# A change to a kernel

A Trainium2 kernel in Tile for eight cores. Each change is traced through the code before it is run; then its result is given, and at the end why.

## The inputs

From the reference program:

~~~python
kernel_name = 'mk_seq_preln_d1_jaxref_r4_11a00e'
~~~

The reference program's inputs, by name, type and shape, before any split over the cores:

~~~text
L0_attn_x: bfloat16 [2, 2048, 1024]
L0_attn_Wq_d: bfloat16 [1024, 12]
L0_attn_bq_d: bfloat16 [12]
L0_attn_W_qk: bfloat16 [12, 128]
L0_attn_b_qk: bfloat16 [128]
L0_attn_Wkv_d: bfloat16 [1024, 4]
L0_attn_bkv_d: bfloat16 [4]
L0_attn_Wv_u: bfloat16 [4, 1024]
L0_attn_bv_u: bfloat16 [1024]
L0_attn_Wo: bfloat16 [1024, 1024]
L0_attn_bo: bfloat16 [1024]
L0_ffn_lora_A: bfloat16 [8, 16, 1024]
L0_ffn_lora_B: bfloat16 [8, 1024, 16]
L0_ffn_W: bfloat16 [1024, 1024]
L0_ffn_bias: bfloat16 [1024]
L0_ffn_lora_weights: bfloat16 [8]
~~~

## The kernel

This version passes the check below.

~~~python
from contextlib import ExitStack
import numpy as np
import ml_dtypes
import concourse.bass as bass
from concourse import mybir
F32 = mybir.dt.float32
BF = mybir.dt.bfloat16
I16 = mybir.dt.int16
I32 = mybir.dt.int32
AF = mybir.ActivationFunctionType
OP = mybir.AluOpType
AX = mybir.AxisListType
ALPHA, GAMMA, FIT = 0.50390625, 0.25, 0.7535041
SAFE_SCORE = 70.0
ALL = [list(range(8))]
CORES = ("core_a", "core_b", "hbm")
bf = ml_dtypes.bfloat16
def input_shard_spec():
    return {
        "L0_attn_x": ("core_a", ("core_b", "hbm"), None),
        "L0_ffn_W": (None, CORES),
        "L0_ffn_lora_A": (None, None, CORES),
    }
def _constants():
    shift = round(-128.0 * np.log2(FIT) * 4) / 4
    c1 = np.zeros((128, 428), np.float32)
    c1[:, 0:128] = np.eye(128)
    selk = c1[0:5, 128:256]
    for j in range(4):
        for l in range(4):
            selk[1 + l, 32 * j + l] = 0.5 if j < 3 else 64.0
        selk[0, 32 * j + 4] = 1.0 if j < 3 else 184.0
    selk[0, 96 + 5] = 16256.0
    selk[0, 96 + 6] = 0.6640625
    selk[0, 96 + 7] = shift
    for l in range(4):
        c1[l, 256 + l] = 2.0
    c1[4, 260:288] = 1.0
    for g in range(1, 4):
        c1[0:13, 300 + 32 * g : 313 + 32 * g] = np.eye(13)
    c1 = c1.astype(bf)
    f = np.zeros((128, 5), np.float32)
    f[:, 0] = 1.0
    f[96:100, 0] = 1.0 / np.log(2.0)
    for h in range(4):
        f[32 * h : 32 * h + 32, 1 + h] = 1.0
    c1[:, 288:298] = f.view(np.uint16).view(bf)
    wqc = np.zeros((128, 8, 4, 32), np.float32)
    for g in range(1, 4):
        wqc[32 * g + 12, :, :, 5] = 1.0
        wqc[32 * g + 12, :, :, 7] = 1.0
    pair = np.tile(np.eye(64, dtype=np.float32) / 1024, (2, 2))
    return c1[:, 0:128].copy(), c1[:, 128:].copy(), wqc.reshape(128, 1024).astype(bf), pair
def kernel(tc, ins, outs):
    nc = tc.nc
    PE, ACT, DVE, POOL = nc.tensor, nc.scalar, nc.vector, nc.gpsimd
    c0_np, c1_np, wqc_np, pair_np = _constants()
    c_0 = nc.inline_tensor(c0_np, name="c_0")
    c_1 = nc.inline_tensor(c1_np, name="c_1")
    c_wq = nc.inline_tensor(wqc_np, name="c_wq")
    c_pair = nc.inline_tensor(pair_np, name="c_pair")
    x_d = ins["L0_attn_x"].rearrange("a s d -> (a s) d")
    out_d = outs[0].rearrange("b s d -> (b s) d").rearrange("(c t p) (h f) -> t h p c f", c=8, t=8, p=64, h=2)
    with ExitStack() as es:
        cp = es.enter_context(tc.tile_pool(name="const", bufs=1))
        wk = es.enter_context(tc.tile_pool(name="work", bufs=2))
        ps = es.enter_context(tc.tile_pool(name="ps", bufs=1, space=bass.MemoryType.PSUM))
        es.enter_context(tc.manual_schedule())
        def bank(tag, dt=F32, n=1, bufs=1):
            w = 512 * n * (1 if dt == F32 else 2)
            return ps.tile([128, w], dt, tag=tag, bufs=bufs, name="ps" + tag)
        def psA(dt=F32):
            return bank("A", dt, 2, 2)
        def psD(dt=F32):
            return bank("D", dt, 1, 2)
        def psV(dt=F32):
            return bank("V", dt)
        def psE(dt=F32):
            return bank("E", dt)
        ACT.preload_act_table_set("natural_log_exp_and_others")
        bsel = nc.tensor.partition_id() // 4
        x_sb = [cp.tile([128, 1024], BF, name=f"x{t}") for t in range(4)]
        ident_t = cp.tile([128, 128], BF, name="ident")
        ident = ident_t[:]
        c1 = cp.tile([128, 300], BF, name="c1")
        selk = c1[0:5, 0:128]
        selv = c1[0:32, 128:160]
        repl = c1[0:13, 172:300]
        qsc = c1[:, 160:162].bitcast(F32)
        maskb = c1[:, 162:170].bitcast(F32)
        wd = cp.tile([128, 8, 18], BF, name="wd")
        bd = cp.tile([128, 17], BF, name="bd")
        wqk = cp.tile([13, 128], BF, name="wqk")
        wq = cp.tile([128, 8, 4, 32], BF, name="wq")
        POOL.memset(wd[:, :, 12:13], 0.0)
        POOL.memset(wd[:, :, 17:18], 1.0 / 1024)
        POOL.memset(bd[:, 12:13], 1.0)
        nc.sync.dma_start(out=ident_t[:], in_=c_0[:, :])
        ACT.dma_start(out=x_sb[0][:], in_=x_d[0:128, :])
        nc.sync.dma_start(out=wd[:, :, 0:12], in_=ins["L0_attn_Wq_d"].rearrange("(p c) n -> p c n", p=128))
        ACT.dma_start(out=wd[:, :, 13:17], in_=ins["L0_attn_Wkv_d"].rearrange("(p c) n -> p c n", p=128))
        nc.sync.dma_start(out=x_sb[1][:], in_=x_d[128:256, :])
        nc.sync.dma_start(out=x_sb[2][:], in_=x_d[256:384, :])
        nc.sync.dma_start(out=x_sb[3][:], in_=x_d[384:512, :])
        nc.sync.dma_start(out=c1[:], in_=c_1[:, :])
        nc.sync.dma_start(out=bd[:, 0:12], in_=ins["L0_attn_bq_d"][None, :].broadcast_to([128, 12]))
        nc.sync.dma_start(out=bd[:, 13:17], in_=ins["L0_attn_bkv_d"][None, :].broadcast_to([128, 4]))
        nc.sync.dma_start(out=wqk[0:12, :], in_=ins["L0_attn_W_qk"][:, :])
        nc.sync.dma_start(out=wqk[12:13, :], in_=ins["L0_attn_b_qk"][None, :])
        nc.sync.dma_start(out=wq[:].rearrange("k h j r -> k (h j r)"), in_=c_wq[:, :])
        eps = cp.tile([128, 1], F32, name="eps")
        POOL.memset(eps[:], 1e-5)
        onesd = cp.tile([128, 128], BF, name="onesd")
        POOL.memset(onesd[:], 1.0 / 1024)
        wdc = cp.tile([128, 8, 18], BF, name="wdc")
        POOL.memset(wdc[:, :, 17:18], 1.0 / 1024)
        cb = cp.tile([128, 4, 128], BF, name="cb")
        POOL.memset(cb[:], 0.0)
        ones = cp.tile([128, 128], BF, name="ones")
        POOL.memset(ones[:], 1.0)
        ss = cp.tile([128, 4], F32, name="ss")
        junk = cp.tile([128, 1024], BF, name="junk")
        xT = [wk.tile([128, 8, 128], BF, name="xT", tag="P", bufs=13) for t in range(4)]
        pm = psE()
        cps = psV()
        def down(t):
            for c in range(8):
                PE.matmul(cps[:, t * 32 : t * 32 + 18], xT[t][:, c, :], wdc[:, c, :], start=(c == 0), stop=(c == 7))
        for t in range(4):
            tr = (psD, psD, psA, psA)[t](BF)
            xv = x_sb[t][:].rearrange("p (k c) -> p c k", c=8)
            for c in range(8):
                PE.transpose(tr[:, c * 128 : (c + 1) * 128], xv[:, c, :], ident)
            if t == 0:
                for c in range(8):
                    PE.matmul(pm[:, 0:17], onesd[:], wd[:, c, 0:17], start=(c == 0), stop=(c == 7))
            ACT.activation(junk[:], x_sb[t][:], AF.Square, accum_out=ss[:, t : t + 1])
            DVE.tensor_copy(xT[t][:].rearrange("p c t -> p (c t)"), tr[:, 0:1024])
            if t == 0:
                DVE.tensor_tensor(wdc[:, :, 0:17], wd[:, :, 0:17],
                                  pm[:, None, 0:17].broadcast_to([128, 8, 17]), OP.subtract)
            if t >= 2:
                down(t - 2)
        down(2)
        down(3)
        pw = psE()
        PE.matmul(pw[:, 0:128], repl, wqk[:], start=True, stop=True)
        wsq = cp.tile([13, 128], BF, name="wsq")
        POOL.tensor_tensor(wsq[:], wqk[:], wqk[:], OP.mult)
        for a in range(2):
            ACT.copy(wq[:, a * 4 : a * 4 + 4, :, 0:4],
                     pw[:, 0:128].rearrange("k (a j b l) -> k a b j l", a=2, j=4, b=4)[:, a])
        cv = cps[:, 0:128].rearrange("p (t n) -> p t n", t=4)
        mm = cp.tile([128, 4], F32, name="mm")
        mu = cp.tile([128, 4], F32, name="mu")
        var = cp.tile([128, 4], F32, name="var")
        r1 = cp.tile([128, 4], F32, name="r1")
        cf = cp.tile([128, 4, 17], F32, name="cf")
        DVE.tensor_copy(mu[:], cv[:, :, 17])
        DVE.tensor_tensor(mm[:], mu[:], mu[:], OP.mult)
        DVE.scalar_tensor_tensor(var[:], ss[:], 1.0 / 1024, mm[:], OP.mult, OP.subtract)
        ACT.activation(r1[:], var[:], AF.Ln, bias=eps[:])
        ACT.activation(r1[:], r1[:], AF.Exp, scale=-0.5)
        DVE.tensor_tensor(cf[:], cv[:, :, 0:17], r1[:, :, None].broadcast_to([128, 4, 17]), OP.mult)
        DVE.tensor_tensor(cb[:, :, 0:5], cf[:, :, 12:17], bd[:, None, 12:17].broadcast_to([128, 4, 5]), OP.add)
        DVE.tensor_tensor(cb[:, :, 32:128].rearrange("p t (g n) -> p t g n", g=3)[:, :, :, 0:13],
                          cf[:, :, None, 0:13].broadcast_to([128, 4, 3, 13]),
                          bd[:, None, None, 0:13].broadcast_to([128, 4, 3, 13]), OP.add)
        pq = psD(BF)
        for t in range(4):
            PE.transpose(pq[:, t * 128 : (t + 1) * 128], cb[:, t, :], ident)
        cq = cp.tile([128, 512], BF, name="cq")
        DVE.tensor_copy(cq[:], pq[:, 0:512])
        kall = cp.tile([5, 8, 512], BF, name="kall")
        with tc.collective(replica_groups=ALL, shared_outs=[kall[:]], sems=1) as cc:
            (recv,) = cc.sems
            cc.remote_dma_broadcast_einops(kall[:], cq[0:5, :], remote_sem=recv, repeat="R p f -> S p R f")
            cc.wait_inc(recv, 16, acquire=[kall[:]])
        qf = cp.tile([128, 8, 512], BF, name="qf")
        def q_mm(dsts):
            for hb in range(8):
                for g, (tt, dst) in enumerate(dsts):
                    r = slice(32 + 32 * g, 45 + 32 * g)
                    PE.matmul(dst[:, hb * 64 : (hb + 1) * 64], wq[r, hb, :, :].rearrange("k j r -> k (j r)"),
                              cq[r, tt * 64 : (tt + 1) * 64], start=(hb == 0), stop=(hb == 7), skip_group_check=True)
        qa, qb = psA(), psA()
        qd, qd2, qe, qv_ = psD(), psD(), psE(), psV()
        q_mm([(0, qa[:, 0:512]), (1, qa[:, 512:1024]), (4, qd)])
        q_mm([(2, qb[:, 0:512]), (3, qb[:, 512:1024]), (5, qd2)])
        ACT.activation(qf[:, 0:2, :].rearrange("p a f -> p (a f)"), qa[:], AF.Copy, scale=qsc)
        ACT.activation(qf[:, 2:4, :].rearrange("p a f -> p (a f)"), qb[:], AF.Copy, scale=qsc)
        sqc = cp.tile([128, 4, 45], F32, name="sqc")
        nr = cp.tile([128, 2, 4], F32, name="nr")
        nrm = cp.tile([128, 2], BF, name="nrm")
        DVE.tensor_tensor(sqc[:], cb[:, :, 0:45], cb[:, :, 0:45], OP.mult)
        DVE.tensor_reduce(nr[:, 0, :], sqc[:, :, 32:45], AX.X, OP.add)
        DVE.tensor_reduce(nr[:, 1, :], sqc[:, :, 1:5], AX.X, OP.add)
        DVE.tensor_reduce(nrm[:], nr[:], AX.X, OP.max)
        PE.matmul(qe[0:1, 0:128], ones[0:13, 0:1], wsq[:], start=True, stop=True)
        for s in range(2):
            PE.matmul(qe[0:1, 128 + s * 128 : 256 + s * 128], nrm[:, s : s + 1], ident, start=True, stop=True)
        sm = cp.tile([1, 8], F32, name="sm")
        wn = cp.tile([1, 32], F32, name="wn")
        DVE.tensor_scalar(qf[:, 4, :], qd[:], qsc, None, OP.mult)
        DVE.tensor_reduce(sm[:, 0:2], qe[0:1, 128:384].rearrange("p (s f) -> p s f", s=2), AX.X, OP.max)
        kn = cp.tile([1, 2], BF, name="kn")
        DVE.tensor_copy(kn[:], sm[:, 1:2].broadcast_to([1, 2]))
        knall = cp.tile([1, 8, 2], BF, name="knall")
        with tc.collective(replica_groups=ALL, shared_outs=[knall[:]], sems=1) as cc:
            (recv2,) = cc.sems
            cc.remote_dma_broadcast_einops(knall[:], kn[:], remote_sem=recv2, repeat="R p f -> S p R f")
            cc.wait_inc(recv2, 16, acquire=[knall[:]])
        kf = cp.tile([128, 2048], BF, name="kf")
        ka, kb = psA(), psA()
        for g in range(4):
            PE.matmul((ka, kb)[g // 2][:, (g % 2) * 512 : (g % 2) * 512 + 512], selk,
                      kall[:, bass.ds(bsel * 4 + g, 1), :], start=True, stop=True)
        qe2 = psD()
        q_mm([(6, qe2), (7, qv_)])
        ACT.copy(kf[:, 0:512], ka[:, 0:512])
        DVE.tensor_copy(kf[:, 512:1024], ka[:, 512:1024])
        ACT.copy(kf[:, 1024:1536], kb[:, 0:512])
        DVE.tensor_copy(kf[:, 1536:2048], kb[:, 512:1024])
        DVE.tensor_reduce(wn[:], qe[0:1, 0:128].rearrange("p (h l) -> p h l", l=4), AX.X, OP.add)
        DVE.tensor_reduce(sm[:, 2:3], wn[:], AX.X, OP.max)
        DVE.tensor_tensor(sm[:, 3:4], sm[:, 2:3], sm[:, 0:1], OP.mult)
        flag = cp.tile([1, 1], I32, name="flag")
        DVE.tensor_reduce(sm[:, 4:5], knall[:].rearrange("p r f -> p (r f)"), AX.X, OP.max)
        DVE.tensor_scalar(flag[:], sm[:, 4:5], sm[:, 3:4], 4.0 * SAFE_SCORE * SAFE_SCORE, OP.mult, OP.is_gt)
        ACT.activation(qf[:, 7, :], qv_[:], AF.Copy, scale=qsc)
        ACT.activation(qf[:, 6, :], qe2[:], AF.Copy, scale=qsc)
        DVE.tensor_scalar(qf[:, 5, :], qd2[:], qsc, None, OP.mult)
        need = nc.values_load(flag[:], min_val=0, max_val=1)
        with tc.If(need):
            qall = qf[:].rearrange("p a f -> p (a f)")
            with tc.For_i(0, 64) as i:
                qs = wk.tile([128, 64], BF, name="qs")
                DVE.tensor_copy(qs[:], qall[:, bass.ds(i * 64, 64)])
                mx = wk.tile([64, 4, 4], F32, name="mx")
                for j in range(4):
                    rows = slice(32 * j, 32 * j + 4)
                    for g in range(2):
                        pa = psA()
                        for s in range(2):
                            PE.matmul(pa[0:64, s * 512 : (s + 1) * 512], qs[rows, :],
                                      kf[rows, (2 * g + s) * 512 : (2 * g + s + 1) * 512], start=True, stop=True)
                        DVE.tensor_reduce(mx[:, j, g : g + 1], pa[0:64, :], AX.X, OP.max)
                    DVE.tensor_tensor(mx[:, j, 2:3], mx[:, j, 0:1], mx[:, j, 1:2], OP.max)
                z4 = wk.tile([64, 128], BF, name="z4")
                DVE.memset(z4[:], 0.0)
                DVE.tensor_scalar(z4[:, 4:128:32], mx[:, :, 2], -1.0, None, OP.mult)
                DVE.tensor_scalar(z4[:, 100:101], mx[:, 3, 2:3], -np.log(2.0) / 128, None, OP.mult)
                DVE.tensor_copy(z4[:, 102:103], z4[:, 100:101])
                pd = psD()
                PE.matmul(pd[:, 0:64], z4[:], ident[0:64, 0:64], start=True, stop=True)
                DVE.tensor_tensor(qall[:, bass.ds(i * 64, 64)], qs[:], pd[:, 0:64], OP.add)
        v_act = cp.tile([128, 16, 32], BF, name="v_act")
        v_al = cp.tile([128, 16, 32], BF, name="v_al")
        v_ga = cp.tile([128, 16, 32], BF, name="v_ga")
        def v_feat():
            pv = psE()
            for c in range(16):
                PE.matmul(pv[:, c * 32 : (c + 1) * 32], kf[0:32, c * 128 : (c + 1) * 128], selv,
                          start=(c == 0), stop=(c == 15), skip_group_check=True)
            DVE.tensor_copy(v_act[:].rearrange("p c l -> p (c l)"), pv[:])
            DVE.tensor_scalar(v_al[:], v_act[:], ALPHA, None, OP.mult)
            DVE.tensor_scalar(v_ga[:], v_act[:], GAMMA, None, OP.mult)
        w_sb = cp.tile([128, 8, 128], BF, name="w_sb")
        a_sb = cp.tile([128, 128], BF, name="a_sb")
        coefb = cp.tile([128, 1], BF, name="coefb")
        b_sb = cp.tile([128, 8, 128], BF, name="b_sb")
        wo_sb = cp.tile([128, 8, 1024], BF, name="wo_sb")
        wv_sb = cp.tile([4, 1024], BF, name="wv_sb")
        bv_sb = cp.tile([128, 8], BF, name="bv_sb")
        bo_sb = cp.tile([1, 1024], BF, name="bo_sb")
        fb = cp.tile([128, 512], BF, name="fb")
        x2 = cp.tile([128, 8, 512], BF, name="x2")
        pair = cp.tile([128, 128], F32, name="pair")
        POOL.tensor_copy(w_sb[0:1, 0, 0:1], knall[0:1, 0, 0:1])
        nc.sync.dma_start(out=w_sb[:], in_=ins["L0_ffn_W"].rearrange("(c p) d -> p c d", p=128))
        nc.sync.dma_start(out=a_sb[:], in_=ins["L0_ffn_lora_A"].rearrange("n r d -> (n r) d"))
        nc.sync.dma_start(out=coefb[:], in_=ins["L0_ffn_lora_weights"][:, None].broadcast_to([8, 16]))
        nc.sync.dma_start(out=b_sb[:], in_=ins["L0_ffn_lora_B"].rearrange("n (p c) r -> p n (c r)", p=128))
        nc.sync.dma_start(out=wv_sb[:], in_=ins["L0_attn_Wv_u"][:, :])
        nc.sync.dma_start(out=wo_sb[:], in_=ins["L0_attn_Wo"].rearrange("(c p) d -> p c d", p=128))
        nc.sync.dma_start(out=bv_sb[:], in_=ins["L0_attn_bv_u"].rearrange("(c p) -> p c", p=128))
        nc.sync.dma_start(out=bo_sb[:], in_=ins["L0_attn_bo"][None, :])
        nc.sync.dma_start(out=pair[:], in_=c_pair[:, :])
        nc.sync.dma_start(out=fb[:], in_=ins["L0_ffn_bias"].rearrange("(h f) -> h f", h=2)[:, None, :].broadcast_to([2, 64, 512]))
        x_h = x_d.rearrange("(t p) (h f) -> h p t f", p=64, h=2)
        for h in range(2):
            nc.sync.dma_start(out=x2[h * 64 : h * 64 + 64], in_=x_h[h])
        bt = cp.tile([128, 1024], BF, name="bt")
        a_s = cp.tile([128, 128], BF, name="a_s")
        wsh = cp.tile([128, 1024], BF, name="wsh")
        weff = cp.tile([128, 8, 1024], BF, name="weff")
        wcomb = cp.tile([128, 1024], BF, name="wcomb")
        browp = cp.tile([128, 2, 512], BF, name="browp")
        bb = cp.tile([128, 512], BF, name="bb")
        bvp = cp.tile([128, 8, 32], BF, name="bvp")
        sel4 = cp.tile([128, 64], BF, name="sel4")
        keep = {}
        def w_bt():
            coef = cp.tile([128, 1], F32, name="coef")
            POOL.tensor_scalar(coef[:], coefb[:], 2.0, None, OP.mult)
            POOL.tensor_scalar(a_s[:], a_sb[:], coef[:], None, OP.mult)
            p = psE(BF)
            for c in range(8):
                PE.transpose(p[:, c * 128 : (c + 1) * 128], b2[:, c, :, :].rearrange("p n r -> p (n r)"), ident)
            DVE.tensor_copy(bt[:].rearrange("k (p c) -> k c p", c=8), p[:].rearrange("k (c p) -> k c p", c=8))
        def w_eff(h):
            p = psE()
            for q in range(4):
                PE.matmul(p[:, q * 128 : (q + 1) * 128], w_sb[:, h * 4 + q, :], ident, start=(q == 0), stop=False,
                          skip_group_check=True)
            PE.matmul(p[:], a_s[:], bt[:, h * 512 : (h + 1) * 512], start=False, stop=True, skip_group_check=True)
            DVE.tensor_copy(wsh[:, h * 512 : (h + 1) * 512], p[:])
        def w_gather():
            with tc.collective(replica_groups=ALL, shared_outs=[weff[:]], sems=1) as cc:
                (recv,) = cc.sems
                cc.remote_dma_broadcast_einops(weff[:], wsh[:], remote_sem=recv, repeat="R p f -> S p R f")
                cc.wait_inc(recv, 16, acquire=[weff[:]])
        def w_vb():
            p = psE(BF)
            for c in range(8):
                PE.transpose(p[:, c * 4 : c * 4 + 4], wv_sb[:, c * 128 : (c + 1) * 128], ident[0:4, 0:4])
            wvt = cp.tile([128, 8, 4], BF, name="wvt")
            DVE.tensor_copy(wvt[:], p[:, 0:32].rearrange("p (c l) -> p c l", c=8))
            for a in range(2):
                w4 = wvb[:, 528 * a : 528 * a + 640].rearrange("p (j s) -> p j s", s=160)
                for h in range(4):
                    POOL.tensor_scalar(w4[:, :, h * 4 : h * 4 + 4], wvt[:, a * 4 : a * 4 + 4, :], maskb[:, h : h + 1],
                                       None, OP.mult)
        def w_comb(h, q):
            if q == 0:
                keep["p"] = psE()
            p = keep["p"]
            for c in range(q * 2, q * 2 + 2):
                PE.matmul(p[:], wvb[:, c * 128 : (c + 1) * 128], wo_sb[:, c, h * 512 : (h + 1) * 512],
                          start=(c == 0), stop=(c == 7))
            if q == 3:
                DVE.tensor_copy(wcomb[:, h * 512 : (h + 1) * 512], p[:])
        def w_brow(h):
            sl = slice(h * 512, (h + 1) * 512)
            p = psE()
            for k in range(2):
                for g in range(4):
                    c = 4 * k + g
                    PE.matmul(p[32 * g : 32 * g + 32, :], bvp[:, c, :], wo_sb[:, c, sl], start=(k == 0),
                              stop=(k == 1 and g > 0), skip_group_check=True)
            PE.matmul(p[0:32, :], ident[0:1, 0:32], bo_sb[:, sl], start=False, stop=True, skip_group_check=True)
            DVE.tensor_copy(browp[:, h, :], p[:])
        def w_bb():
            p = psE()
            for h in range(2):
                PE.matmul(p[h * 64 : h * 64 + 64, :], sel4[:], browp[:, h, :], start=True, stop=True,
                          skip_group_check=True)
            DVE.tensor_copy(bb[:], p[:])
        def w_x2(t):
            POOL.tensor_tensor(x2[:, t, :], x2[:, t, :], bb[:], OP.add)
        b2 = cp.tile([128, 8, 8, 16], BF, name="b2")
        wvb = cp.tile([128, 1168], BF, name="wvb")
        def w_pre():
            POOL.memset(wvb[:], 0.0)
            POOL.memset(bvp[:], 0.0)
            POOL.tensor_copy(bvp[:, :, 0], bv_sb[:])
            POOL.memset(sel4[:], 0.0)
            for g in range(4):
                POOL.memset(sel4[32 * g : 32 * g + 1, :], 1.0)
            POOL.tensor_copy(b2[:].rearrange("p c n r -> p n c r"), b_sb[:].rearrange("p n (c r) -> p n c r", c=8))
        Z = (0, None)
        bg = [Z, (400, v_feat)] + [Z] * 6 + [(0, w_pre)] + [Z] * 3 + [(600, w_bt), Z, Z]
        bg += [(650, lambda: w_eff(0)), Z, (650, lambda: w_eff(1)), Z, (0, w_gather), (300, w_vb), Z, Z]
        for h in range(2):
            bg += [(635, lambda h=h, q=q: w_comb(h, q)) for q in range(4)] + [Z]
        bg += [(900, lambda: w_brow(0)), Z, (900, lambda: w_brow(1)), Z, (372, w_bb), Z, (0, lambda: w_x2(0))]
        def epilogue(t, ctxT):
            x1 = wk.tile([128, 512], BF, name="x1")
            x1c = wk.tile([128, 512], BF, name="x1c")
            xb = wk.tile([128, 512], BF, name="xb")
            x1T = wk.tile([128, 4, 128], BF, name="x1T")
            st = wk.tile([128, 4], F32, name="st")
            osb = wk.tile([128, 512], BF, name="osb")
            gj = wk.tile([128, 512], BF, name="gj")
            def e3():
                p = psE()
                for h in range(2):
                    PE.matmul(p[h * 64 : h * 64 + 64, :], ctxT[:], wcomb[:, h * 512 : (h + 1) * 512],
                              start=True, stop=False, skip_group_check=True)
                DVE.scalar_tensor_tensor(x1[:], p[:], 1.0, x2[:, t, :], OP.mult, OP.add, accum_out=st[:, 0:1])
                POOL.tensor_tensor(xb[:], x1[:], fb[:], OP.add)
            def e4():
                p = psE()
                PE.matmul(p[:, 0:1], pair[:], st[:, 0:1], start=True, stop=True)
                DVE.tensor_scalar(x1c[:], x1[:], p[:, 0:1], None, OP.subtract)
                DVE.tensor_tensor_reduce(gj[:], x1c[:], x1c[:], 1.0, 0.0, OP.mult, OP.add, st[:, 1:2])
                if t < 7:
                    w_x2(t + 1)
            def e4b():
                p = psE(BF)
                for c in range(4):
                    PE.transpose(p[:, c * 128 : (c + 1) * 128], x1c[:, c * 128 : (c + 1) * 128], ident)
                DVE.tensor_copy(x1T[:].rearrange("p c t -> p (c t)"), p[:, 0:512])
            def e6():
                p = psE()
                PE.matmul(p[:, 0:1], pair[:], st[:, 1:2], start=True, stop=True)
                ACT.activation(st[:, 2:3], p[:, 0:1], AF.Ln, bias=eps[:])
                ACT.activation(st[:, 3:4], st[:, 2:3], AF.Exp, scale=-0.5)
            def e7(q):
                if q == 0:
                    keep["f"] = psE()
                p = keep["f"]
                for c in range(q * 2, q * 2 + 2):
                    for h in range(2):
                        PE.matmul(p[h * 64 : h * 64 + 64, :], x1T[:, c % 4, (c // 4) * 64 : (c // 4) * 64 + 64],
                                  weff[:, c, h * 512 : (h + 1) * 512], start=(c == 0), stop=(c == 7),
                                  skip_group_check=True)
                if q == 3:
                    DVE.scalar_tensor_tensor(osb[:], p[:], st[:, 3:4], xb[:], OP.mult, OP.add)
            def e8():
                ev = wk.tile([128, 8, 512], BF, name="ev", bufs=3)
                with tc.collective(replica_groups=ALL, shared_outs=[ev[:]], sems=1) as cc:
                    (recv,) = cc.sems
                    cc.remote_dma_broadcast_einops(ev[:], osb[:], remote_sem=recv, repeat="R p f -> S p R f")
                    cc.wait_inc(recv, 16, acquire=[ev[:]])
                for h in range(2):
                    nc.sync.dma_start(out=out_d[t, h], in_=ev[h * 64 : h * 64 + 64])
            return [Z, Z, (372, e3), Z, (200, e4), Z, (400, e4b), (200, e6), Z] + [
                (635, lambda q=q: e7(q)) for q in range(4)] + [Z, (0, e8)]
        T = 8
        Ps, Ds, V = {}, {}, {}
        cur = {}
        def scores(m):
            tt, s = m // 24, m % 24
            A = psA()
            units = [((2 * s + u) // 3, (2 * s + u) % 3) for u in range(2)]
            for u, (kc, j) in enumerate(units):
                PE.matmul(A[:, u * 512 : (u + 1) * 512], kf[32 * j : 32 * j + 32, kc * 128 : (kc + 1) * 128],
                          qf[32 * j : 32 * j + 32, tt, :], start=True, stop=True)
            for kc in range(16):
                if dstep(tt, kc) == s:
                    D = psD()
                    PE.matmul(D[:], kf[96:128, kc * 128 : (kc + 1) * 128], qf[96:128, tt, :], start=True, stop=True)
                    if kc % 2 == 0:
                        cur["u"] = wk.tile([128, 2, 512], I16, name="u", tag="u", bufs=3)
                    DVE.tensor_scalar(cur["u"][:, kc % 2, :], D[:], 0.0, None, OP.max)
                    if kc % 2 == 1:
                        expd(tt, kc // 2)
            P = wk.tile([128, 1024], BF, name="P", tag="P", bufs=13)
            ACT.activation(P[:], A[:], AF.Exp)
            for u, (kc, j) in enumerate(units):
                Ps[tt, kc, j] = P[:, u * 512 : (u + 1) * 512]
        def dstep(tt, kc):
            return kc * 3 // 2 if tt < T - 1 else kc * 5 // 4
        def expd(tt, q):
            u = cur["u"][:].rearrange("p k f -> p (k f)")
            z = wk.tile([128, 1024], I16, name="z", tag="z", bufs=3)
            e = wk.tile([128, 1024], I16, name="e", tag="e", bufs=6)
            d = wk.tile([128, 1024], BF, name="d", tag="d", bufs=6)
            DVE.tensor_scalar(z[:], u, 127, 0x3F80, OP.bitwise_and, OP.bitwise_or)
            DVE.tensor_scalar(e[:], u, -128, None, OP.bitwise_and)
            POOL.tensor_tensor(d[:], u.bitcast(BF), z[:].bitcast(BF), OP.mult)
            Ds[tt, q] = (e, d)
        def av(tt, kc):
            if kc == 0:
                V[tt] = psV()
            v = V[tt]
            e, d = Ds[tt, kc // 2]
            half = slice((kc % 2) * 512, (kc % 2) * 512 + 512)
            mm = [(3, v_al, e[:].bitcast(BF)[:, half])] + [(j, v_act, Ps[tt, kc, j]) for j in range(3)]
            mm += [(3, v_ga, d[:, half])]
            for i, (j, w, x) in enumerate(mm):
                PE.matmul(v[32 * j : 32 * j + 32, :], w[:, kc, :], x, start=(kc == 0 and i < 4), stop=(kc == 15 and i > 0),
                          skip_group_check=True)
        def finish(tt):
            ctxT = wk.tile([128, 64], BF, name="ctxT")
            vt = wk.tile([128, 16, 32], F32, name="vt")
            rec = wk.tile([128, 16], F32, name="rec")
            ctx = wk.tile([128, 2, 8, 4], BF, name="ctx")
            DVE.transpose(vt[:].rearrange("p c l -> p (c l)"), V[tt][:])
            DVE.reciprocal(rec[:], vt[:, :, 4])
            DVE.tensor_tensor(ctx[:].rearrange("p t h l -> p h t l"),
                              vt[:].rearrange("p (h t) l -> p h t l", t=2)[:, :, :, 0:4],
                              rec[:].rearrange("p (h t) -> p h t", t=2)[:, :, :, None].broadcast_to([128, 8, 2, 4]),
                              OP.mult)
            DVE.transpose(ctxT[:], ctx[:].rearrange("p t h l -> p (t h l)"))
            return ctxT
        N = 24 * T
        queue = []
        for tt in range(T):
            for kc in range(16):
                p = (3 * kc + 2) // 2 + 2
                d = dstep(tt, kc | 1) + 6 + (kc % 2)
                hold = 2 if tt and kc < 2 else 0
                queue.append((tt, kc, 24 * tt + max(p, d) + hold))
        credit = 0
        m = 0
        while m < N or queue or bg:
            if m < N:
                scores(m)
            credit = min(max(credit, -400) + 532, 850)
            while queue and (queue[0][2] <= m or m >= N):
                tt, kc, _ = queue.pop(0)
                av(tt, kc)
                credit -= 635
                if kc == 15:
                    bg += epilogue(tt, finish(tt))
                if m < N:
                    break
            while bg and (bg[0][0] <= credit + 330 + 60 * max(0, len(bg) - 4) or m >= N):
                cost, f = bg.pop(0)
                credit -= cost
                if f:
                    f()
                elif m < N:
                    break
            m += 1
~~~

## The check

Each version is built for the chip and then run in the instruction-level simulator with its race detector on. The run must end, and the outputs must be finite and agree with the reference within bounds. A version can fail by a data race, a semaphore race, a deadlock, NaN or inf, wrong values, a read of memory that it has not written, or a refusal by the build. The simulator fills memory that was never written with NaN and refuses most reads of bytes that still belong to an earlier tile. Tile gives a tile its slot at its first write; tiles of one tag take their slots in the order in which the code first writes them, while other ready work may be reordered; a deadlock over slots is found when the kernel is built.

## Change 1, to the kernel above

~~~diff
--- before.py
+++ after.py
@@ -22,29 +22,29 @@
         "L0_ffn_lora_A": (None, None, CORES),
     }
 def _constants():
-    shift = round(-128.0 * np.log2(FIT) * 4) / 4
-    c1 = np.zeros((128, 428), np.float32)
+    bias = (16256.0 - 128.0 * np.log2(FIT)) * np.log(2.0) / 128.0
+    c1 = np.zeros((128, 312), np.float32)
     c1[:, 0:128] = np.eye(128)
     selk = c1[0:5, 128:256]
     for j in range(4):
         for l in range(4):
-            selk[1 + l, 32 * j + l] = 0.5 if j < 3 else 64.0
-        selk[0, 32 * j + 4] = 1.0 if j < 3 else 184.0
-    selk[0, 96 + 5] = 16256.0
-    selk[0, 96 + 6] = 0.6640625
-    selk[0, 96 + 7] = shift
-    for l in range(4):
-        c1[l, 256 + l] = 2.0
-    c1[4, 260:288] = 1.0
+            selk[1 + l, 32 * j + l] = 0.5
+        selk[0, 32 * j + 4] = 1.0
+        selk[0, 32 * j + 5] = 88.0
+        selk[0, 32 * j + 7] = bias - 88.0
+    for g in range(2):
+        for l in range(4):
+            c1[32 * g + l, 256 + l] = 2.0
+        c1[32 * g + 4, 260:288] = 1.0
+    rep = np.zeros((128, 128), np.float32)
     for g in range(1, 4):
-        c1[0:13, 300 + 32 * g : 313 + 32 * g] = np.eye(13)
-    c1 = c1.astype(bf)
-    f = np.zeros((128, 5), np.float32)
-    f[:, 0] = 1.0
-    f[96:100, 0] = 1.0 / np.log(2.0)
-    for h in range(4):
-        f[32 * h : 32 * h + 32, 1 + h] = 1.0
-    c1[:, 288:298] = f.view(np.uint16).view(bf)
+        rep[0:13, 32 * g : 32 * g + 13] = np.eye(13)
+    f = np.zeros((128, 8), np.float32)
+    for r in range(4):
+        f[:, r] = (np.arange(128) % 32 < 5) * 1.0
+        f[32 * r : 32 * r + 32, r] = 128.0
+        f[32 * r : 32 * r + 32, 4 + r] = 1.0
+    c1 = np.concatenate([c1[:, 0:288].astype(bf), f.view(np.uint16).view(bf), rep.astype(bf)], axis=1)
     wqc = np.zeros((128, 8, 4, 32), np.float32)
     for g in range(1, 4):
         wqc[32 * g + 12, :, :, 5] = 1.0
@@ -82,12 +82,12 @@
         x_sb = [cp.tile([128, 1024], BF, name=f"x{t}") for t in range(4)]
         ident_t = cp.tile([128, 128], BF, name="ident")
         ident = ident_t[:]
-        c1 = cp.tile([128, 300], BF, name="c1")
+        c1 = cp.tile([128, 304], BF, name="c1")
         selk = c1[0:5, 0:128]
-        selv = c1[0:32, 128:160]
-        repl = c1[0:13, 172:300]
-        qsc = c1[:, 160:162].bitcast(F32)
-        maskb = c1[:, 162:170].bitcast(F32)
+        selv = c1[:, 128:160]
+        ksc = c1[:, 160:168].bitcast(F32)
+        maskb = c1[:, 168:176].bitcast(F32)
+        repl = c1[0:13, 176:304]
         wd = cp.tile([128, 8, 18], BF, name="wd")
         bd = cp.tile([128, 17], BF, name="bd")
         wqk = cp.tile([13, 128], BF, name="wqk")
@@ -119,8 +119,8 @@
         ones = cp.tile([128, 128], BF, name="ones")
         POOL.memset(ones[:], 1.0)
         ss = cp.tile([128, 4], F32, name="ss")
-        junk = cp.tile([128, 1024], BF, name="junk")
-        xT = [wk.tile([128, 8, 128], BF, name="xT", tag="P", bufs=13) for t in range(4)]
+        junk = wk.tile([128, 1024], BF, name="junk", tag="P", bufs=14)
+        xT = [wk.tile([128, 8, 128], BF, name="xT", tag="P", bufs=14) for t in range(4)]
         pm = psE()
         cps = psV()
         def down(t):
@@ -187,8 +187,8 @@
         qd, qd2, qe, qv_ = psD(), psD(), psE(), psV()
         q_mm([(0, qa[:, 0:512]), (1, qa[:, 512:1024]), (4, qd)])
         q_mm([(2, qb[:, 0:512]), (3, qb[:, 512:1024]), (5, qd2)])
-        ACT.activation(qf[:, 0:2, :].rearrange("p a f -> p (a f)"), qa[:], AF.Copy, scale=qsc)
-        ACT.activation(qf[:, 2:4, :].rearrange("p a f -> p (a f)"), qb[:], AF.Copy, scale=qsc)
+        ACT.copy(qf[:, 0:2, :].rearrange("p a f -> p (a f)"), qa[:])
+        ACT.copy(qf[:, 2:4, :].rearrange("p a f -> p (a f)"), qb[:])
         sqc = cp.tile([128, 4, 45], F32, name="sqc")
         nr = cp.tile([128, 2, 4], F32, name="nr")
         nrm = cp.tile([128, 2], BF, name="nrm")
@@ -201,7 +201,7 @@
             PE.matmul(qe[0:1, 128 + s * 128 : 256 + s * 128], nrm[:, s : s + 1], ident, start=True, stop=True)
         sm = cp.tile([1, 8], F32, name="sm")
         wn = cp.tile([1, 32], F32, name="wn")
-        DVE.tensor_scalar(qf[:, 4, :], qd[:], qsc, None, OP.mult)
+        DVE.tensor_copy(qf[:, 4, :], qd[:])
         DVE.tensor_reduce(sm[:, 0:2], qe[0:1, 128:384].rearrange("p (s f) -> p s f", s=2), AX.X, OP.max)
         kn = cp.tile([1, 2], BF, name="kn")
         DVE.tensor_copy(kn[:], sm[:, 1:2].broadcast_to([1, 2]))
@@ -217,22 +217,33 @@
                       kall[:, bass.ds(bsel * 4 + g, 1), :], start=True, stop=True)
         qe2 = psD()
         q_mm([(6, qe2), (7, qv_)])
-        ACT.copy(kf[:, 0:512], ka[:, 0:512])
-        DVE.tensor_copy(kf[:, 512:1024], ka[:, 512:1024])
-        ACT.copy(kf[:, 1024:1536], kb[:, 0:512])
-        DVE.tensor_copy(kf[:, 1536:2048], kb[:, 512:1024])
+        for g in range(4):
+            src = (ka, kb)[g // 2][:, (g % 2) * 512 : (g % 2) * 512 + 512]
+            if g == 1:
+                for r in range(4):
+                    ACT.activation(kf[:, g * 512 + r * 128 : g * 512 + (r + 1) * 128], src[:, r * 128 : (r + 1) * 128],
+                                   AF.Copy, scale=ksc[:, r : r + 1])
+            else:
+                DVE.tensor_tensor(kf[:, g * 512 : (g + 1) * 512].rearrange("p (r f) -> p r f", r=4),
+                                  src.rearrange("p (r f) -> p r f", r=4),
+                                  ksc[:, :, None].broadcast_to([128, 4, 128]), OP.mult)
         DVE.tensor_reduce(wn[:], qe[0:1, 0:128].rearrange("p (h l) -> p h l", l=4), AX.X, OP.add)
         DVE.tensor_reduce(sm[:, 2:3], wn[:], AX.X, OP.max)
         DVE.tensor_tensor(sm[:, 3:4], sm[:, 2:3], sm[:, 0:1], OP.mult)
         flag = cp.tile([1, 1], I32, name="flag")
         DVE.tensor_reduce(sm[:, 4:5], knall[:].rearrange("p r f -> p (r f)"), AX.X, OP.max)
         DVE.tensor_scalar(flag[:], sm[:, 4:5], sm[:, 3:4], 4.0 * SAFE_SCORE * SAFE_SCORE, OP.mult, OP.is_gt)
-        ACT.activation(qf[:, 7, :], qv_[:], AF.Copy, scale=qsc)
-        ACT.activation(qf[:, 6, :], qe2[:], AF.Copy, scale=qsc)
-        DVE.tensor_scalar(qf[:, 5, :], qd2[:], qsc, None, OP.mult)
+        ACT.copy(qf[:, 7, :], qv_[:])
+        ACT.copy(qf[:, 6, :], qe2[:])
+        DVE.tensor_copy(qf[:, 5, :], qd2[:])
         need = nc.values_load(flag[:], min_val=0, max_val=1)
         with tc.If(need):
             qall = qf[:].rearrange("p a f -> p (a f)")
+            kp = wk.tile([128, 2048], BF, name="kp", tag="ev", bufs=3)
+            for g in range(4):
+                pd = psD()
+                PE.matmul(pd[:], selk, kall[:, bass.ds(bsel * 4 + g, 1), :], start=True, stop=True)
+                DVE.tensor_copy(kp[:, g * 512 : (g + 1) * 512], pd[:])
             with tc.For_i(0, 64) as i:
                 qs = wk.tile([128, 64], BF, name="qs")
                 DVE.tensor_copy(qs[:], qall[:, bass.ds(i * 64, 64)])
@@ -243,24 +254,24 @@
                         pa = psA()
                         for s in range(2):
                             PE.matmul(pa[0:64, s * 512 : (s + 1) * 512], qs[rows, :],
-                                      kf[rows, (2 * g + s) * 512 : (2 * g + s + 1) * 512], start=True, stop=True)
+                                      kp[rows, (2 * g + s) * 512 : (2 * g + s + 1) * 512], start=True, stop=True)
                         DVE.tensor_reduce(mx[:, j, g : g + 1], pa[0:64, :], AX.X, OP.max)
                     DVE.tensor_tensor(mx[:, j, 2:3], mx[:, j, 0:1], mx[:, j, 1:2], OP.max)
                 z4 = wk.tile([64, 128], BF, name="z4")
                 DVE.memset(z4[:], 0.0)
                 DVE.tensor_scalar(z4[:, 4:128:32], mx[:, :, 2], -1.0, None, OP.mult)
-                DVE.tensor_scalar(z4[:, 100:101], mx[:, 3, 2:3], -np.log(2.0) / 128, None, OP.mult)
-                DVE.tensor_copy(z4[:, 102:103], z4[:, 100:101])
                 pd = psD()
                 PE.matmul(pd[:, 0:64], z4[:], ident[0:64, 0:64], start=True, stop=True)
                 DVE.tensor_tensor(qall[:, bass.ds(i * 64, 64)], qs[:], pd[:, 0:64], OP.add)
         v_act = cp.tile([128, 16, 32], BF, name="v_act")
         v_al = cp.tile([128, 16, 32], BF, name="v_al")
         v_ga = cp.tile([128, 16, 32], BF, name="v_ga")
+        def rk(c):
+            return slice(32, 64) if c % 4 == 0 else slice(0, 32)
         def v_feat():
             pv = psE()
             for c in range(16):
-                PE.matmul(pv[:, c * 32 : (c + 1) * 32], kf[0:32, c * 128 : (c + 1) * 128], selv,
+                PE.matmul(pv[:, c * 32 : (c + 1) * 32], kf[rk(c), c * 128 : (c + 1) * 128], selv[rk(c)],
                           start=(c == 0), stop=(c == 15), skip_group_check=True)
             DVE.tensor_copy(v_act[:].rearrange("p c l -> p (c l)"), pv[:])
             DVE.tensor_scalar(v_al[:], v_act[:], ALPHA, None, OP.mult)
@@ -404,7 +415,9 @@
             def e6():
                 p = psE()
                 PE.matmul(p[:, 0:1], pair[:], st[:, 1:2], start=True, stop=True)
-                ACT.activation(st[:, 2:3], p[:, 0:1], AF.Ln, bias=eps[:])
+                keep["s"] = p
+            def e6b():
+                ACT.activation(st[:, 2:3], keep["s"][:, 0:1], AF.Ln, bias=eps[:])
                 ACT.activation(st[:, 3:4], st[:, 2:3], AF.Exp, scale=-0.5)
             def e7(q):
                 if q == 0:
@@ -418,38 +431,44 @@
                 if q == 3:
                     DVE.scalar_tensor_tensor(osb[:], p[:], st[:, 3:4], xb[:], OP.mult, OP.add)
             def e8():
-                ev = wk.tile([128, 8, 512], BF, name="ev", bufs=3)
+                ev = wk.tile([128, 8, 512], BF, name="ev", tag="ev", bufs=3)
                 with tc.collective(replica_groups=ALL, shared_outs=[ev[:]], sems=1) as cc:
                     (recv,) = cc.sems
                     cc.remote_dma_broadcast_einops(ev[:], osb[:], remote_sem=recv, repeat="R p f -> S p R f")
                     cc.wait_inc(recv, 16, acquire=[ev[:]])
                 for h in range(2):
                     nc.sync.dma_start(out=out_d[t, h], in_=ev[h * 64 : h * 64 + 64])
-            return [Z, Z, (372, e3), Z, (200, e4), Z, (400, e4b), (200, e6), Z] + [
+            return [Z, Z, (372, e3), Z, (200, e4), Z, (400, e4b), (200, e6), Z, (0, e6b)] + [
                 (635, lambda q=q: e7(q)) for q in range(4)] + [Z, (0, e8)]
         T = 8
         Ps, Ds, V = {}, {}, {}
         cur = {}
+        ORDER = ((1, 2, 3), (0, 2, 3), (0, 3, 1), (0, 1, 2))
         def scores(m):
             tt, s = m // 24, m % 24
             A = psA()
-            units = [((2 * s + u) // 3, (2 * s + u) % 3) for u in range(2)]
-            for u, (kc, j) in enumerate(units):
-                PE.matmul(A[:, u * 512 : (u + 1) * 512], kf[32 * j : 32 * j + 32, kc * 128 : (kc + 1) * 128],
-                          qf[32 * j : 32 * j + 32, tt, :], start=True, stop=True)
-            for kc in range(16):
-                if dstep(tt, kc) == s:
-                    D = psD()
-                    PE.matmul(D[:], kf[96:128, kc * 128 : (kc + 1) * 128], qf[96:128, tt, :], start=True, stop=True)
-                    if kc % 2 == 0:
-                        cur["u"] = wk.tile([128, 2, 512], I16, name="u", tag="u", bufs=3)
-                    DVE.tensor_scalar(cur["u"][:, kc % 2, :], D[:], 0.0, None, OP.max)
-                    if kc % 2 == 1:
-                        expd(tt, kc // 2)
-            P = wk.tile([128, 1024], BF, name="P", tag="P", bufs=13)
+            units = []
+            for u in (2 * s, 2 * s + 1):
+                units.append((u // 3, ORDER[u // 3 % 4][u % 3]))
+            todo = [(A[:, u * 512 : (u + 1) * 512], kc, j) for u, (kc, j) in enumerate(units)]
+            dves = [kc for kc in range(16) if dstep(tt, kc) == s]
+            dtile = {}
+            for kc in dves:
+                dtile[kc] = psD()
+                todo.append((dtile[kc][:], kc, kc % 4))
+            for dst, kc, j in todo:
+                PE.matmul(dst, kf[32 * j : 32 * j + 32, kc * 128 : (kc + 1) * 128], qf[32 * j : 32 * j + 32, tt, :],
+                          start=True, stop=True)
+            P = wk.tile([128, 1024], BF, name="P", tag="P", bufs=14)
             ACT.activation(P[:], A[:], AF.Exp)
             for u, (kc, j) in enumerate(units):
                 Ps[tt, kc, j] = P[:, u * 512 : (u + 1) * 512]
+            for kc in dves:
+                if kc % 2 == 0:
+                    cur["u"] = wk.tile([128, 2, 512], I16, name="u", tag="u", bufs=3)
+                DVE.tensor_scalar(cur["u"][:, kc % 2, :], dtile[kc][:], 1.0 / np.log(2.0), 0.0, OP.mult, OP.max)
+                if kc % 2 == 1:
+                    expd(tt, kc // 2)
         def dstep(tt, kc):
             return kc * 3 // 2 if tt < T - 1 else kc * 5 // 4
         def expd(tt, q):
@@ -461,16 +480,24 @@
             DVE.tensor_scalar(e[:], u, -128, None, OP.bitwise_and)
             POOL.tensor_tensor(d[:], u.bitcast(BF), z[:].bitcast(BF), OP.mult)
             Ds[tt, q] = (e, d)
-        def av(tt, kc):
-            if kc == 0:
+        def av(tt, g, i):
+            if g == 0 and i == 0:
                 V[tt] = psV()
             v = V[tt]
-            e, d = Ds[tt, kc // 2]
-            half = slice((kc % 2) * 512, (kc % 2) * 512 + 512)
-            mm = [(3, v_al, e[:].bitcast(BF)[:, half])] + [(j, v_act, Ps[tt, kc, j]) for j in range(3)]
-            mm += [(3, v_ga, d[:, half])]
-            for i, (j, w, x) in enumerate(mm):
-                PE.matmul(v[32 * j : 32 * j + 32, :], w[:, kc, :], x, start=(kc == 0 and i < 4), stop=(kc == 15 and i > 0),
+            def p(r, j):
+                return v_act, 4 * g + r, Ps.pop((tt, 4 * g + r, j))
+            def ed(r, k):
+                x = Ds[tt, 2 * g + r // 2][k]
+                return (v_al, v_ga)[k], 4 * g + r, x[:].bitcast(BF)[:, (r % 2) * 512 : (r % 2) * 512 + 512]
+            rounds = (
+                lambda: (ed(0, 0), p(0, 1), p(0, 2), p(0, 3)),
+                lambda: (p(1, 0), ed(1, 0), p(1, 2), p(1, 3)),
+                lambda: (ed(0, 1), ed(1, 1), ed(2, 0), p(2, 3)),
+                lambda: (p(2, 0), p(2, 1), ed(2, 1), ed(3, 0)),
+                lambda: (p(3, 0), p(3, 1), p(3, 2), ed(3, 1)),
+            )
+            for j, (w, kc, x) in enumerate(rounds[i]()):
+                PE.matmul(v[32 * j : 32 * j + 32, :], w[:, kc, :], x, start=(g == 0 and i == 0), stop=(g == 3 and i == 4),
                           skip_group_check=True)
         def finish(tt):
             ctxT = wk.tile([128, 64], BF, name="ctxT")
@@ -488,24 +515,27 @@
         N = 24 * T
         queue = []
         for tt in range(T):
-            for kc in range(16):
-                p = (3 * kc + 2) // 2 + 2
-                d = dstep(tt, kc | 1) + 6 + (kc % 2)
-                hold = 2 if tt and kc < 2 else 0
-                queue.append((tt, kc, 24 * tt + max(p, d) + hold))
+            for g in range(4):
+                for i, (pk, dk) in enumerate(((0, 0), (1, 1), (2, 2), (3, 3), (3, 3))):
+                    p = (3 * (4 * g + pk) + 2) // 2 + 2
+                    d = dstep(tt, (4 * g + dk) | 1) + 6
+                    hold = 2 if tt and g == 0 and i < 2 else 0
+                    queue.append((tt, g, i, 24 * tt + max(p, d) + hold))
         credit = 0
         m = 0
         while m < N or queue or bg:
             if m < N:
                 scores(m)
             credit = min(max(credit, -400) + 532, 850)
-            while queue and (queue[0][2] <= m or m >= N):
-                tt, kc, _ = queue.pop(0)
-                av(tt, kc)
-                credit -= 635
-                if kc == 15:
+            done = 0
+            while queue and (queue[0][3] <= m or m >= N):
+                tt, g, i, _ = queue.pop(0)
+                av(tt, g, i)
+                credit -= 263 if done else 372
+                done += 1
+                if g == 3 and i == 4:
                     bg += epilogue(tt, finish(tt))
-                if m < N:
+                if m < N and (done == 2 or credit < 100):
                     break
             while bg and (bg[0][0] <= credit + 330 + 60 * max(0, len(bg) - 4) or m >= N):
                 cost, f = bg.pop(0)
~~~

### Trace

1. Hunks in order.
- `_constants`: `selk`, `selv`, the scale/mask table `f` and `rep` are relaid.
- `c1` tile: 300 to 304 columns, views moved, `ksc` new.
- `junk` moves to tag P, now 14 slots.
- `qf` is filled by plain copies.
- `kf` is filled with per-block scaling.
- Fallback: new `kp` in tag `ev`.
- `v_feat`: `rk(c)` selects the operand rows.
- `e6` is split into `e6`/`e6b`, with PSUM tag E held between.
- `scores`, `av` and the queue are reordered over tags A, D, V, P, u, e, d.

2. Do the constant columns agree? 288 + 16 + 128 = 432, and minus the first 128 gives 304, the tile width. `f` has 8 fp32 columns, so `ksc` is 160:168, `maskb` 168:176 and `repl` 176:304. The stacked order is `f` then `rep`. Closed.

3. Do the scaled keys give the right exponent? For block r of each 512, `ksc` is 128 on rows 32r to 32r+31; elsewhere it is 1 on rows 0..4 of each group and 0 on rows 5..31. For kc%4 == j the dot product is 128*(score + 88 + bias - 88), with bias = 16308.3*0.693147/128, about 88.313. The DVE multiplies by `1.0 / np.log(2.0)`, giving 128*score/ln2 + 16308, the old target. Rows 5 and 7 of q are 1 through `wqc`. In the other groups rows 5 and 7 become 0, so `AF.Exp` sees the plain score. The product 88*128 is exact in bf16, and 0.313 rounds by about 0.001, negligible after scaling. The values hold.

4. Are the new operands legal? `DVE.tensor_tensor(kf..., src..., ksc...)` has one PSUM and one SBUF input, which VectorE allows. `ACT.activation` takes `ksc[:, r : r + 1]` as a [128,1] pointer. Blocks g=0 (DVE) and g=1 (ACT) of `ka` lie in separate 2 KiB banks, so the two engines do not meet there. `selv[rk(c)]` starts at partition 0 or 32, as does `kf[rk(c), ...]`.

5. Is `selv` filled at rows 32..36? `for g in range(2)` writes `c1[32 * g + l, 256 + l] = 2.0` and `c1[32 * g + 4, 260:288] = 1.0`. For c%4 == 0 group 0 carries the 128 factor, so reading group 1 (scale 1) is numerically right: 0.5k*2 = k.

6. Which PE row tiles write `pv`? The old loop always used `kf[0:32, ...]`, row tile 0. Now:
- c=0: rows 32:64, columns 0:32, `start=(c == 0)`.
- c=1: rows 0:32, columns 32:64, no start.
- c=2, 3: rows 0:32.
- c=4: rows 32:64, columns 128:160, and likewise at 8 and 12.
- c=15: rows 0:32, columns 480:512, stop.

`pv = psE()` is one tile of 512 fp32, one bank, and every output spans all 128 partitions. The row tiles therefore alternate inside one bank and all its quadrants at 0→1, 3→4, 4→5, 7→8, 8→9, 11→12 and 12→13.

7. Does anything separate those writes? The 16 matmuls are consecutive on PE, with no reader until `DVE.tensor_copy(v_act...)`, so no semaphore round trip falls between c=0 and c=1. The Trainium skill, on PSUM, states that different row tiles may not access one bank at the same time, that the ISA does not restrict it, and that software must synchronise. It reports a PSUM collision at four or more fp32 columns per matmul; here there are 32. The TensorE page adds that matmuls in distinct row groups run concurrently, starting about 4 ns apart. Program order of start and end does not keep them from overlapping. Tile gives two PE writes queue order only, which does not cover different row tiles. No printed line closes this.

8. Does other code mix row tiles in a bank? `q_mm` sends g=0, 1, 2 to three different banks: `qa[:, 0:512]`, `qa[:, 512:1024]` and `qd`. `scores` sends each unit to its own bank of A, or to its own D. In the fallback, each `pa` is drained by a reduce before reuse. `w_brow` goes from K=128 to K=1 at row 0, sharing a row group with its predecessor. Only `v_feat` alternates disjoint row tiles in one bank.

9. Is the V accumulation right? Round 0 starts the four quadrants once, in j order 0..3. `ed(0,0)`, `ed(0,1)` and the rest go to quadrant kc%4. Each group issues, per r, three P pieces and two e/d pieces: 20 matmuls in 5 rounds of 4. These are K=128 column tiles on disjoint partitions, which may share a bank. Stop falls at g=3, i=4. Clean.

10. Can tag P (14) or e/d (6) deadlock? For tt=0, group 0 rounds become ready at 7, 7, 10, 10, 10; group 1 at 13, 13, 16, 16, 16. At one round per step, P of s=5 is freed by step 12, leaving P 5..12 open: 8 of 14. With the hold of 2, round 4 comes at 13: 9 open. For e/d, q=0 is freed at round 2 and q=1 at round 4, so about four of six are open. The last tile, with `kc * 5 // 4`, still gives at most one D per step. `junk` frees after four squares. No cycle appears.

11. E tag: `e6` stores `keep["s"]`, and `e6b` reads it before the next `psE()` in the FIFO `bg`; later epilogues append behind. `kp` is 4 KiB in an 8 KiB `ev` slot, and its only readers are inside the `If`. `kall` was acquired earlier, so its second read is ordered. In SBUF `junk`'s 2 KiB pays for the extra P slot.

12. Weighing: the arithmetic, slots and bank lifetimes close. The one open place is `v_feat`: matmuls from row tiles 32 and 0 write bank E back to back with no wait. It is in straight-line code on every run, ahead of any `av`. The forecast is a PSUM bank conflict between PE writes, with some doubt over whether the detector models row-tile overlap.

Verdict before the run: it fails with a data race (chance of passing: 40 in 100).

### Result

The version failed with a data race.

~~~text
concourse.bass_interp.WorkerRaceCondition: Worker process crashed during simulation: 1 (exit code 1), 2 (exit code 1), 3 (exit code 1), 4 (exit code 1), 6 (exit code 1), 7 (exit code 1)
Worker 1 raised bass_rust.PsumBankConflict: PSUM bank conflict (core 0): PE WRITE(psE_533) and the earlier PE WRITE(psE_533) both use PSUM bank 0, partitions 0-31, and nothing orders them: the earlier instruction is PE instruction #310 and engine PE is only synchronized with PE instructions through #296. PSUM collision: two Tensor Engine matmuls from different row tiles (stationary operands at SBUF partitions 32 and 0, tiling mode 32x128) write the same PSUM bank quadrant (partitions 0-127 and 0-127) without ordering. The PE array runs different row tiles of one tiling mode concurrently; on tr [cut]
Prior Instruction I-534 :  PE Matmult out=[dt.float32@psE_533_set:[[512, 128], [1, 32]]] in=[dt.bfloat16@c1_113_set+9856:[[304, 32], [1, 32]], dt.bfloat16@kf_347_set+65536:[[2048, 32], [1, 128]]] start_tensor_calc=True stop_tensor_calc=False tile_size=(32, 128) tile_position=(32, 0) ldweights=False  layer=timed_kernel
Current Instruction I-535 :  PE Matmult out=[dt.float32@psE_533_set+32:[[512, 128], [1, 32]]] in=[dt.bfloat16@c1_113_set+128:[[304, 32], [1, 32]], dt.bfloat16@kf_347_set+128:[[2048, 32], [1, 128]]] start_tensor_calc=False stop_tensor_calc=False tile_size=(32, 128) tile_position=(0, 0) ldweights=False  layer=timed_kernel
Prior Instruction Traceback:
File "kernel.py", line 544, in kernel
f()
File "kernel.py", line 274, in v_feat
PE.matmul(pv[:, c * 32 : (c + 1) * 32], kf[rk(c), c * 128 : (c + 1) * 128], selv[rk(c)],
~~~

## Trying a fix

Steps 6 and 7 found this fault: I-534 and I-535 are `v_feat`'s c=0 and c=1, row tiles 32 and 0, both in `psE_533`, bank 0. A repair can give each row tile its own bank; tag V is idle until `av`.

~~~diff
--- before.py
+++ after.py
@@ -270,9 +270,12 @@
             return slice(32, 64) if c % 4 == 0 else slice(0, 32)
         def v_feat():
-            pv = psE()
+            pv, pz = psE(), psV()
             for c in range(16):
-                PE.matmul(pv[:, c * 32 : (c + 1) * 32], kf[rk(c), c * 128 : (c + 1) * 128], selv[rk(c)],
-                          start=(c == 0), stop=(c == 15), skip_group_check=True)
-            DVE.tensor_copy(v_act[:].rearrange("p c l -> p (c l)"), pv[:])
+                PE.matmul((pz if c % 4 == 0 else pv)[:, c * 32 : (c + 1) * 32],
+                          kf[rk(c), c * 128 : (c + 1) * 128], selv[rk(c)],
+                          start=(c < 2), stop=(c in (12, 15)), skip_group_check=True)
+            for p, rs in ((pz, slice(0, 1)), (pv, slice(1, 4))):
+                DVE.tensor_copy(v_act[:].rearrange("p (g r) l -> p g r l", r=4)[:, :, rs, :],
+                                p[:].rearrange("p (g r l) -> p g r l", r=4, l=32)[:, :, rs, :])
             DVE.tensor_scalar(v_al[:], v_act[:], ALPHA, None, OP.mult)
             DVE.tensor_scalar(v_ga[:], v_act[:], GAMMA, None, OP.mult)
~~~

All four row-tile-32 matmuls now write bank V and the twelve from row tile 0 write bank E, each bank with its own start. The two copies read only written columns and fill all 16 blocks. Tag V gains one tile between `qv_`, read before the loop, and `V[0]`, first written at step 7, while `v_feat` runs at step 1, so no slot cycle arises. A fault in the reordered score and value steps could still have been hidden, which keeps some doubt. Chance of passing: 84 in 100.

The patched version passed the check.

The run confirms that with the row tile 32 products in bank V and the others in bank E the check passes; the patched version was not run on a chip. The patch cures the fault and keeps every part of the change. It gives up one copy out of PSUM made two, and an otherwise free tag V: `v_feat` must wait for the read of `qv_`, and `V[0]` for a copy. No other place needs mending. Banks of their own are one repair and not the only one: ordering the writes of different row tiles to the bank would also meet the rule.

## Why change 1 failed

The deciding rule, in the Trainium skill on PSUM and in the message, is that different row tiles of one tiling mode may not write one bank × quadrant unordered; PE queue order does not separate them. Before the change `kf[0:32, ...]` served every c, so a single row tile wrote the bank.

The hazard is not the simulator's alone: the skill reports error 1004 measured on trn2 for such writes. This kernel on a chip: not run.

The trace in hindsight. The forecast before the run was right. Steps 6 and 7 decided it: they list the seven row-tile changes and say why queue order does not serve.

Step 10 is false in its count. "leaving P 5..12 open: 8 of 14" does not follow: units 9 to 11 are kc 3, and unit 9 lies in s=4, so s=4 and s=5 are both held until round 4. At one round per step, P 4..12 (9) are open before that round at step 12, and 6..12 (7) after it. With the hold, "9 open" is 10 before (4..13) and 8 after. All stay under 14, so its conclusion stands.

Step 3 overstates one rounding: `bias - 88.0` is about 0.3127, which bf16 rounds to 0.3125, a change of about 0.0002 and not 0.001; its conclusion stands.

The failing run settles step 12's doubt whether the detector models row-tile overlap: it does. The patched version's pass shows no second fault behind the first.

To carry over. When a change makes matmuls into one PSUM bank take operands from different start partitions with a short contraction, list the row tile of each consecutive write: PE program order does not order different row tiles of one tiling mode on the same bank and quadrant.
